# A change to a kernel

A Trainium2 kernel in raw Bass. Each change is traced through the code before it is run; then its result is given, and at the end why.

## The inputs

From the reference program:

~~~python
kernel_name = 'mk_conv_preact_d2_conv_nhwc256_r4_9e721c'
~~~

The reference program's inputs, by name, type and shape:

~~~text
x: float32 [8, 32, 32, 64]
L0_conv_wg: float32 [3, 3, 64]
L0_conv_wg1: float32 [3, 3, 64]
L0_conv_g_gamma: float32 [64]
L0_conv_g_beta: float32 [64]
L0_conv_g_mean: float32 [64]
L0_conv_g_var: float32 [64]
L0_conv_g1_gamma: float32 [64]
L0_conv_g1_beta: float32 [64]
L0_conv_g1_mean: float32 [64]
L0_conv_g1_var: float32 [64]
L0_conv_out_gamma: float32 [64]
L0_conv_out_beta: float32 [64]
L0_conv_out_mean: float32 [64]
L0_conv_out_var: float32 [64]
L1_conv_w_offset: float32 [3, 3, 64, 27]
L1_conv_b_offset: float32 [27]
L1_conv_filt: float32 [64, 64, 3, 3]
~~~

## The kernel

This version passes the check below. Parts that the changes do not touch are left out, as marked.

~~~python
import concourse.bass as bass
from concourse import mybir
from contextlib import ExitStack
import numpy as np
B, H, W, C = 8, 32, 32, 64
P = 128
UNITS = B
SIDES = P // H
WS = W // SIDES
WC = WS * C
GROUP_SIZE = 2
GROUPS = C // GROUP_SIZE
K2 = 9
OFFS = 3 * K2
DT, BN_EPS, GN_EPS = 0.2, 0.001, 1e-05
STEPS = 5
NDIR = 5
LO = 2
TY = TX = H + LO + 1
ENTRY = 4 * C
ENTRIES = B * TY * TX
CLIP_LOW, CLIP_HIGH = -float(LO), H + 0.5
ROUND = 1.5 * 2.0 ** 23
PAIRS = WS // 2
LEFT, RIGHT = PAIRS, PAIRS + 1
SLOTS = PAIRS + 2
ROW_ORDER = (1, 0, 2)
COLS = 4
GROUPS_U = WS // COLS
TAP_PAIRS = (K2 + 1) // 2
PARTS = ((0, 4), (4, TAP_PAIRS))
NB = 5
RING = 4
UNUSED = 8
TABLE_DMAS = 2 * SIDES
NAMES = ("eye", "prev", "next", "diff", "diff2", "diff_in_left", "diff_at_left", "diff_in_right", "diff_at_right",
         "smooth", "smooth_neg", "smooth_neg_in_left", "smooth_neg_at_left", "smooth_in_right", "smooth_at_right",
         "minus", "prev_neg", "halo", "to_above", "to_below")
PLACE = {name: i * P for i, name in enumerate(NAMES)}
C_MASK = len(NAMES) * P
C_BASE = C_MASK + C
C_ALL = C_BASE + WS * 2 * K2
CONST_PARTS = ((0, PLACE["diff"]), (PLACE["diff"], PLACE["smooth"]), (PLACE["smooth"], PLACE["minus"]),
               (PLACE["minus"], C_MASK), (C_MASK, C_ALL))
EYE, DIFF, SMOOTH, SHIFTS, PLACES = range(len(CONST_PARTS))
TAPS, BN_VALUES = 2 * 3 * 4, 4 * 3
LAST = B * WS - 1
SIDES_OF_C = P // C
LAST_TAPS = ((0, 6), (6, 8))
FAR_TAPS = (1, 1, 1, 1, 1, 1, 1, 1)
# ... lines 51 to 57 stand in the diff
AT_Y = 3 * C + 2 * WC + H
AT_RIGHT, AT_BELOW = (C, AT_Y), (AT_Y, C)
AT_LEFT, AT_ABOVE = (2 * C + WC, AT_Y + WC), (AT_Y + WC, 2 * C + WC)
AT_OWN = AT_Y + 2 * WC + H
PROD_ALL = AT_OWN + WC
DVE_PIECES = """
rows1+0 mean1+0 bnpa+0 rowsq1+0 bnpb+0 var1+0 bnpc+0 shw+0 scale1+0 dif+0 cells+0 edges1+0 bnout+0 den+0 diff+0
force+0 dgx+0 coefx+0 dgy+0 px0+0 coefy+0 py0+0 vown+0 prod0+0 seed1+0 px1+0 py1+0 prod1+0 seed2+0 px2+0 py2+0
prod2+0 seed3+0 px3+0 py3+0 prod3+0 seed4+0 px4+0 py4+0 prod4+0 rows1+1 mean1+1 rows2+0 final+0 mean2+0 rowsq2+0
var2+0 scale2+0 rowsq1+1 edges2+0 samp0+0 var1+1 scale1+1 samp1+0 edges1+1 samp2+0 rowc+0 den+1 diff+1 dgx+1
force+1 coefx+1 dgy+1 coefy+1 px0+1 py0+1 vown+1 prod0+1 seed1+1 coef0+1 rows1+2 px1+1 py1+1 prod1+1 px2+1
seed2+1 mult@0 py2+1 prod2+1 seed3+1 px3+1 py3+1 prod3+1 mult@1 px4+1 seed4+1 py4+1 prod4+1 mult@2 rows2+1
final+1 mult@3 mean2+1 mean1+2 rowsq2+1 rowsq1+2 var2+1 scale2+1 var1+2 edges2+1 add@0 scale1+2 samp1+1 mult@4
edges1+2 samp2+1 rowc+1 mult@5 den+2 mult@6 diff+2 dgx+2 force+2 mult@7 coefx+2 dgy+2 coefy+2 px0+2 py0+2 vown+2
prod0+2 seed1+2 coef0+2 mult@8 px1+2 py1+2 prod1+2 px2+2 seed2+2 py2+2 prod2+2 seed3+2 rows1+3 px3+2 add@1 py3+2
prod3+2 mult@9 px4+2 seed4+2 py4+2 prod4+2 mult@10 rows2+2 final+2 mult@11 mean2+2 mean1+3 rowsq2+2 rowsq1+3
var2+2 scale2+2 var1+3 edges2+2 add@2 scale1+3 samp1+2 mult@12 edges1+3 samp2+2 rowc+2 mult@13 den+3 mult@14
diff+3 dgx+3 force+3 mult@15 coefx+3 dgy+3 coefy+3 px0+3 py0+3 vown+3 prod0+3 seed1+3 coef0+3 mult@16 px1+3
py1+3 prod1+3 px2+3 seed2+3 py2+3 prod2+3 seed3+3 rows1+4 px3+3 add@3 py3+3 prod3+3 mult@17 px4+3 seed4+3 py4+3
prod4+3 mult@18 rows2+3 final+3 mult@19 mean2+3 mean1+4 rowsq2+3 rowsq1+4 var2+3 scale2+3 var1+4 edges2+3 add@4
scale1+4 samp1+3 mult@20 edges1+4 samp2+3 rowc+3 mult@21 den+4 mult@22 diff+4 dgx+4 force+4 mult@23 coefx+4
dgy+4 coefy+4 px0+4 py0+4 vown+4 prod0+4 seed1+4 coef0+4 mult@24 px1+4 py1+4 prod1+4 px2+4 seed2+4 py2+4 prod2+4
seed3+4 rows1+5 px3+4 add@5 py3+4 prod3+4 mult@25 px4+4 seed4+4 py4+4 prod4+4 mult@26 rows2+4 final+4 mult@27
mean2+4 mean1+5 rowsq2+4 rowsq1+5 var2+4 scale2+4 var1+5 edges2+4 add@6 scale1+5 samp1+4 mult@28 edges1+5
samp2+4 rowc+4 mult@29 den+5 mult@30 diff+5 dgx+5 force+5 mult@31 coefx+5 dgy+5 coefy+5 px0+5 py0+5 vown+5
prod0+5 seed1+5 coef0+5 mult@32 px1+5 py1+5 prod1+5 px2+5 seed2+5 py2+5 prod2+5 seed3+5 rows1+6 px3+5 add@7
py3+5 prod3+5 mult@33 px4+5 seed4+5 py4+5 prod4+5 mult@34 rows2+5 final+5 mult@35 mean2+5 mean1+6 rowsq2+5
rowsq1+6 var2+5 scale2+5 var1+6 edges2+5 add@8 scale1+6 samp1+5 mult@36 edges1+6 samp2+5 rowc+5 mult@37 den+6
mult@38 diff+6 dgx+6 force+6 mult@39 coefx+6 dgy+6 coefy+6 px0+6 py0+6 vown+6 prod0+6 seed1+6 coef0+6 mult@40
px1+6 py1+6 prod1+6 px2+6 seed2+6 py2+6 prod2+6 seed3+6 rows1+7 px3+6 add@9 py3+6 prod3+6 mult@41 px4+6 seed4+6
py4+6 prod4+6 mult@42 rows2+6 final+6 mult@43 mean2+6 mean1+7 rowsq2+6 rowsq1+7 var2+6 scale2+6 var1+7 edges2+6
add@10 scale1+7 samp1+6 mult@44 edges1+7 samp2+6 rowc+6 mult@45 den+7 mult@46 diff+7 dgx+7 force+7 mult@47
coefx+7 dgy+7 coefy+7 px0+7 py0+7 vown+7 prod0+7 seed1+7 coef0+7 mult@48 px1+7 py1+7 prod1+7 px2+7 seed2+7 py2+7
prod2+7 seed3+7 px3+7 add@11 py3+7 prod3+7 mult@49 px4+7 seed4+7 py4+7 prod4+7 mult@50 rows2+7 final+7 mult@51
mean2+7 rowsq2+7 var2+7 scale2+7 edges2+7 mult@52 add@12 samp1+7 samp2+7 rowc+7 mult@53 mult@54 mult@55 mult@56
add@13 mult@57 mult@58 mult@59 add@14 mult@60 mult@61 mult@62 mult@63 add@15"""
ACT_PIECES = """
squares1+0 root1+0 biasc+0 cb1+0 main1+0 gxs+0 cb0+0 gys+0 log+0 exp+0 dcopy+0 c0+0 gate0+0 pcopy+0 init+0
gate1+0 edgec+0 tF+0 tL+0 tR+0 tC+0 tB+0 tU+0 tO+0 relu+0 squares1+1 squares2+0 root2+0 haloc+0 main2+0 sides+0
root1+1 sig+0 main1+1 cb0+1 gys+1 gxs+1 log+1 gate0+1 cb1+1 exp+1 dcopy+1 c0+1 gate1+1 pcopy+1 edgec+1 tR+1 tL+1
tU+1 tB+1 tO+1 tF+1 tC+1 copy0@0 copy1@0 copy0@1 relu+1 copy1@1 copy0@2 copy1@2 squares2+1 squares1+2 root2+1
copy0@3 haloc+1 copy1@3 main2+1 root1+2 main1+2 sig+1 cb0+2 gxs+2 copy0@4 gys+2 copy1@4 log+2 gate0+2 cb1+2
exp+2 copy0@5 dcopy+2 c0+2 copy1@5 gate1+2 pcopy+2 copy0@6 edgec+2 copy1@6 tR+2 copy0@7 tL+2 tU+2 tB+2 tO+2 tF+2
copy1@7 tC+2 copy0@8 copy1@8 copy0@9 relu+2 copy1@9 copy0@10 copy1@10 squares2+2 squares1+3 root2+2 copy0@11
haloc+2 copy1@11 main2+2 root1+3 main1+3 sig+2 cb0+3 gxs+3 copy0@12 gys+3 copy1@12 log+3 gate0+3 cb1+3 exp+3
copy0@13 dcopy+3 c0+3 copy1@13 gate1+3 pcopy+3 copy0@14 edgec+3 copy1@14 tR+3 copy0@15 tL+3 tU+3 tB+3 tO+3 tF+3
# ... lines 104 to 123 left out
halo+0 turn2+0 warm1+0 offa+0 sq1+1 off+0 turn+1 gy+1 row+0 conv0a+1 gx+1 conv0b+1 conv0+1 init+1 conv1a+1
conv1b+1 conv1+1 edge+1 own+1 fR+1 stx0+1 sty0+1 fL+1 fU+1 sto0+1 fB+1 stx1+1 fO+1 sty1+1 fF+1 sto1+1 fC+1
sum1+2 stx2+1 flip0@0 sty2+1 sto2+1 flip1@0 stx3+1 sty3+1 filt@0 sto3+1 flip0@1 stx4+1 sty4+1 sto4+1 flip1@1
back+1 filt@1 flip0@2 sum2+1 flip1@2 filt@2 sq2+1 flip0@3 sq1+2 halo+1 flip1@3 turn2+1 filt@3 off+1 turn+2 gx+2
# ... lines 128 to 130 left out
stx4+2 sty4+2 sto4+2 flip1@9 back+2 filt@9 flip0@10 sum2+2 flip1@10 filt@10 sq2+2 flip0@11 sq1+3 halo+2 flip1@11
# ... lines 132 to 135 left out
sum2+3 flip1@18 filt@18 sq2+3 flip0@19 sq1+4 halo+3 flip1@19 turn2+3 filt@19 off+3 turn+4 gx+4 init+4 row+3
# ... lines 137 to 139 left out
stx4+4 sty4+4 sto4+4 flip1@25 back+4 filt@25 flip0@26 sum2+4 flip1@26 filt@26 sq2+4 flip0@27 sq1+5 halo+4
# ... lines 141 to 144 left out
sum2+5 flip1@34 filt@34 sq2+5 flip0@35 sq1+6 halo+5 flip1@35 turn2+5 filt@35 off+5 turn+6 gx+6 init+6 row+5
# ... lines 146 to 148 left out
stx4+6 sty4+6 sto4+6 flip1@41 back+6 filt@41 flip0@42 sum2+6 flip1@42 filt@42 sq2+6 flip0@43 sq1+7 halo+6
# ... lines 150 to 153 left out
flip1@50 filt@50 sq2+7 flip0@51 halo+7 flip1@51 turn2+7 filt@51 off+7 flip0@52 row+7 flip1@52 filt@52 flip0@53
# ... lines 155 to 161 left out
FILLS = {"sum1": [("sum1", 0, "dve", "mean1")],
# ... lines 163 to 179 left out
         "halo": [("halo", 3, "act", "haloc")],
# ... lines 181 to 194 left out
EMPTIED = {}
for engine, order in (("act", ACT_ORDER), ("dve", DVE_ORDER)):
    when = {piece: n for n, piece in enumerate(order)}
    mine = sorted((when[f[4], f[0]], n) for n, f in enumerate(PLAN) if f[3] == engine)
    for count, (_, n) in enumerate(mine):
        EMPTIED[PLAN[n][:2]] = (engine, count + 1)
def build_program(nc, x_in, taps_in, offw_in, filt_in, offb_in, const_in, out_dram):
# ... lines 202 to 204 left out
    table_y = table.rearrange("(b y x) e -> b y x e", b=B, y=TY)
    with ExitStack() as ctx:
        def sb(name, shape, dt=f32):
            return ctx.enter_context(nc.sbuf_tensor(name, shape, dt))
        def sem(name):
            return ctx.enter_context(nc.semaphore(name))
# ... lines 211 to 242 left out
        force = sb("force", [P, WC])
        edge = sb("edge", [P, 2 * C])
        sum_x, dif_x = c0[:, 0:WC - 2 * C], force[:, 0:WC - 2 * C]
        coef = sb("coef", [P, NDIR, WC])
        coef_T = sb("coef_T", [P, NDIR + 2, WC])
        c0_T, force_T = coef_T[:, NDIR, :], coef_T[:, NDIR + 1, :]
        prod = sb("prod", [P, PROD_ALL])
        image_sums = [sb(f"image_sums{i}", [P, GROUPS]) for i in range(2)]
        out_sum = sb("out_sum", [P, 1])
        out_sums = sb("out_sums", [P, C])
        row_squares = [sb(f"row_squares{i}", [P, GROUPS]) for i in (1, 2)]
        gve = [sb(f"gve{i}", [P, GROUPS]) for i in (1, 2)]
        grstd = [sb(f"grstd{i}", [P, GROUPS]) for i in (1, 2)]
        gtmp = [sb(f"gtmp{i}", [P, GROUPS]) for i in (1, 2)]
        scalars = sb("scalars", [P, 4])
        one, b_const, log_const, minus_one = (scalars[:, i:i + 1] for i in range(4))
        unused = sb("unused", [P, UNUSED])
        pos = sb("pos", [P, WS * 2 * K2])
        low = sb("low", [P, WS * 2 * K2])
        entries = sb("entries", [P, WS * K2])
        mask = sb("mask", [P, WS * K2])
        bottom = sb("bottom", [P, WS * K2])
        top = sb("top", [P, WS * K2])
        corner_w = sb("corner_w", [P, 2, WS, K2 * 4])
        index = sb("index", [P, UNITS * WS * K2], u32)
        pixels = sb("pixels", [P, NB, K2, ENTRY])
        own_0, own_x = pixels[:, 0, 0:2, :], pixels[:, 1, 0:2, :]
        far_pixels = sb("far_pixels", [P, 2, FAR_MOST, ENTRY])
        far_at = sb("far_at", [FAR_MOST, 2, P], u32)
        weighted = sb("weighted", [P, 2, 4, 2 * TAP_PAIRS, C])
        sampled_T = sb("sampled_T", [P, 2, TAP_PAIRS * P])
        banks = ctx.enter_context(nc.psum_tensor("banks", [P, 8, WC], f32))
        a_sq, b_sq, p_ps = banks[:, 0, :], banks[:, 1, :], banks[:, 5, :]
        dp, delta = b_sq, b_sq
        turned = banks[:, 4, :]
        out_ps = [banks[:, 6, k * COLS * C:(k + 1) * COLS * C] for k in range(2)]
        per_group_w = COLS * 4 * K2
        weights_now = [banks[:, 7, k * per_group_w:(k + 1) * per_group_w] for k in range(2)]
        rstd_ps = [banks[:, 7, 2 * per_group_w + i * GROUPS:2 * per_group_w + (i + 1) * GROUPS] for i in (0, 1)]
        s_const = [sem(f"const_in{i}") for i in range(len(CONST_PARTS))]
        s_taps, s_offw, s_filt, s_offb = (
            sem(n) for n in ("taps_in", "offw_in", "filt_in", "offb_in"))
        s_x = [sem(f"x_in{u}") for u in range(UNITS)]
        s_ones = sem("ones_set")
        s_scalars = sem("scalars_set")
        s_setup = sem("zeros_set")
# ... lines 289 to 294 stand in the diff
        s_bn_out = sem("bn_of_output_ready")
        s_shift_w = sem("shift_w_ready")
        s_preset_bank = sem("bank_written_once")
        s_bias = sem("bias_ready")
        s_preset = [sem(f"gate{g}_bank_preset") for g in (0, 1)]
        s_dif = sem("differences_ready")
        s_first = sem("first_own_factor_ready")
        s_full = sem("bank_full")
        s_act = sem("bank_emptied_by_act")
        s_dve = sem("bank_emptied_by_dve")
        s_rows = [[sem(f"row_{what}{i}_ready") for i in (1, 2)] for what in ("sums", "squares")]
        s_square = [sem(f"squares{i}_ready") for i in (1, 2)]
        s_sd = [sem(f"sd{i}_ready") for i in (1, 2)]
        s_xn = sem("xn_ready")
        s_b = sem("squared_gx_ready")
        s_a_sq = sem("squared_gy_ready")
        s_t = sem("t_ready")
        s_seed = sem("reciprocal_seed_ready")
        s_p = sem("p_ready")
        s_dp = sem("d_ready")
        s_p_ps = sem("p_in_psum")
        s_main_rows = sem("moved_rows_ready")
        s_edge_rows = sem("moved_edge_rows_ready")
        s_d = sem("d_copied")
        s_c0 = sem("c0_ready")
        s_edge = sem("edge_ready")
        s_coef = sem("coefficients_ready")
        s_force = sem("force_ready")
        s_pool_own = sem("own_sums_of_image_0_by_step")
        s_own = sem("own_sums_of_image_0_ready")
        s_own_coef = sem("own_coefficient_of_image_0_ready")
        s_gated = sem("gates_times_d_ready")
        s_init = sem("h_set")
        s_seeded = sem("target_seeded")
        s_prod = sem("products_ready")
        s_h = sem("h_ready")
        s_y = sem("y_scaled")
        s_back = sem("y_turned_back")
        s_layer = sem("layer_added")
        s_xn2 = sem("xn2_ready")
        s_pos = sem("positions_read")
        s_index = sem("index_ready")
        s_corners = sem("corner_weights_ready")
        s_pixels = [sem(f"pixels_in{j}") for j in range(NB)]
        s_last = [sem(f"last_pixels_in{j}") for j in range(1, len(LAST_TAPS))]
        s_far = [sem(f"far_pixels_in{u}") for u in range(UNITS)]
# ... lines 341 to 352 left out
        def wc(a):
            return a.rearrange("p (w c) -> p w c", c=C)
        def bank(u, what):
            return banks[:, PLAN[AT[u, what]][2], :]
        def full(u, what):
            return AT[u, what] + 1
        def emptied(u, what):
            engine, count = EMPTIED[u, what]
            return {"act": s_act, "dve": s_dve}[engine], count
        def turned_free(engine, u, what):
            if u:
                engine.wait_ge(s_full, full(u - 1, {"1": "conv1", "2": "off"}[what[-1]]))
        def per_group(a, cols):
            return a.unsqueeze(1).unsqueeze(3).to_broadcast([P, cols, GROUPS, GROUP_SIZE])
        def grouped(a):
            return a.rearrange("p (w g j) -> p w g j", g=GROUPS, j=GROUP_SIZE)
        def every_col(a, cols):
            return a.unsqueeze(1).to_broadcast([P, cols, a.shape[1]])
        def target(m):
            return banks[:, (2, 3)[m % 2], :]
        def source(m):
            return banks[:, (3, 2)[m % 2], :]
        def xn2_own():
            return xn2[:, 1:WS + 1, :].rearrange("p w c -> p (w c)")
        def rows(a):
            return a.rearrange("p (w h) -> p w h", h=H)
        EDGE = slice(H, 2 * P - H)
        EDGE_T = slice(LEFT * P + H, (RIGHT + 1) * P - H)
        def shifted_rows(dst, src, dh):
            if dh == 0:
                return dst[:, :, 1:H], src[:, :, 0:H - 1]
            if dh == 2:
                return dst[:, :, 0:H - 1], src[:, :, 1:H]
            return dst, src
        def load_side(engine, u, i):
            engine.dma_start(x1[u][i * H:(i + 1) * H, :],
                             x_in[u * H:(u + 1) * H, i * WC:(i + 1) * WC]).then_inc(s_x[u], 16)
        def store_sides(engine, u, first, cols, sides):
            for s in sides:
                at = s * WC + first * C
                engine.dma_start(out_dram[u * H:(u + 1) * H, at:at + cols * C],
                                 x1[u][s * H:(s + 1) * H, first * C:(first + cols) * C]).then_inc(s_store, 16)
        def write_side(engine, u, s):
            count = WS + 1 if s == 0 else WS
            side = xn2[s * H:(s + 1) * H, WS + 1 - count:WS + 1, :]
            pairs = bass.AP(tensor=side.tensor, offset=side.offset,
# ... lines 399 to 406 stand in the diff
                a, b = CONST_PARTS[i]
                sp.dma_start(const[:, a:b], const_in[:, a:b]).then_inc(s_const[i], 16)
            for i in (0, 1):
                load_side(sp, 0, i)
            sp.dma_start(taps[:, :], taps_in).then_inc(s_taps, 16)
            load_const(EYE)
            load_const(DIFF)
            load_const(SMOOTH)
            load_const(PLACES)
            load_const(SHIFTS)
            sp.dma_start(off_w[:, :, :].rearrange("p a c -> p (a c)"), offw_in).then_inc(s_offw, 16)
            sp.dma_start(off_b[:, :], offb_in.to_broadcast([P, OFFS])).then_inc(s_offb, 16)
            sp.dma_start(filt[:, :, :].rearrange("p k f -> p (k f)"), filt_in).then_inc(s_filt, 16)
            for u in range(1, RING):
                for i in range(SIDES):
                    load_side(sp, u, i)
            sp.wait_ge(s_zeros, 1)
            zeros = corner_w[0:TY, :, :, :].rearrange("p t w k -> p (t w k)")[:, 0:ENTRY].unsqueeze(1)
            inner = slice(LO, TY - 2)
            for b in range(B):
                for edge_rows in (slice(0, LO), slice(TY - 2, TY)):
                    sp.dma_start(table_y[b, edge_rows, :, :].rearrange("y x e -> x y e"),
                                 zeros.to_broadcast([TX, 2, ENTRY])).then_inc(s_cleared, 16)
                sp.dma_start(table_y[b, inner, 0:TX:TX - 1, :],
                             zeros[0:TY - LO - 2, :, :].to_broadcast([TY - LO - 2, 2, ENTRY])).then_inc(s_cleared, 16)
            def write_table(u):
                sp.wait_ge(*emptied(u, "halo"))
                if u == 0:
                    sp.wait_ge(s_cleared, 16 * 3 * B)
                for side in range(SIDES) if u else TABLE_SP:
# ... lines 437 to 443 stand in the diff
                for n in range(first, last, FAR_LOADED):
                    tap, p = divmod(n, P)
                    _, at = nc.values_load_multi_w_load_instructions(
                        far_at[tap:tap + 1, u % 2, p:p + FAR_LOADED], engines=(mybir.EngineType.SP,), min_val=0,
                        max_val=(ENTRIES - 1) * 4 * ENTRY, skip_runtime_bounds_check_because="positions are clipped")
                    for i in range(FAR_LOADED):
                        sp.dma_start(far_pixels[p + i:p + i + 1, u % 2, tap, :].bitcast(u8),
                                     table_bytes[bass.ds(at[i], 4 * ENTRY)]).then_inc(s_far[u], 16)
            write_table(0)
            fetch_far(0, 0, FAR_TAPS[0] * P)
            for u in range(UNITS):
                if u + 1 < UNITS:
                    write_table(u + 1)
                    fetch_far(u + 1, 0, FAR_FIRST)
                for g in range(GROUPS_U):
                    if g and u + 1 < UNITS:
                        fetch_far(u + 1, FAR_FIRST, FAR_TAPS[u + 1] * P)
                    sp.wait_ge(s_x2, u * GROUPS_U + g + 1)
                    done = (u, g) == (UNITS - 1, GROUPS_U - 1)
                    store_sides(sp, u, g * COLS, COLS - 1 if done else COLS, range(SIDES))
                    if g == 0 and RING <= u + RING - 1 < UNITS:
                        sp.wait_ge(s_store, 16 * SIDES * (u * GROUPS_U + 1))
                        for i in range(SIDES):
                            load_side(sp, u + RING - 1, i)
            sp.wait_ge(s_x2, UNITS * GROUPS_U + 1)
            store_sides(sp, UNITS - 1, WS - 1, 1, (0, 1))
            sp.wait_ge(s_store, 16 * SIDES * (UNITS * GROUPS_U + 1))
        def gathered(col):
            return K2 - (FAR_TAPS[col // WS] if col % WS == FAR_W else 0)
        def arrived(col, k):
            if col == LAST:
                for i, (a, b) in enumerate(LAST_TAPS[1:]):
                    if a <= k < b:
                        return s_last[i]
            return s_pixels[col % NB]
        own_0 = own_0.rearrange("p a (w c) -> p (a w) c", c=C)
        own_x = own_x.rearrange("p a (w c) -> p (a w) c", c=C)
        @block.gpsimd
        def _(pool):
            def first_own_sums():
                gx, gy = wc(gates[:, 0, :]), wc(gates[:, 1, :])
                pool.wait_ge(*emptied(0, "conv0"))
                pool.tensor_tensor(own_x[:, 1:WS - 1, :], gx[:, 2:WS, :], gx[:, 0:WS - 2, :], ALU.subtract).then_inc(s_pool_own, 1)
                pool.wait_ge(*emptied(0, "conv1"))
                pool.tensor_tensor(own_0[:, :, 1:C - 1], gy[:, :, 2:C], gy[:, :, 0:C - 2], ALU.subtract).then_inc(s_pool_own, 1)
                pool.tensor_tensor(own_0[:, :, 0:1], gy[:, :, 1:2], gy[:, :, C - 1:C], ALU.subtract).then_inc(s_pool_own, 1)
                pool.tensor_tensor(own_0[:, :, C - 1:C], gy[:, :, 0:1], gy[:, :, C - 2:C - 1], ALU.subtract).then_inc(s_pool_own, 1)
                pool.wait_ge(s_pool_own, 4)
                pool.tensor_tensor(own_0[:, 1:WS - 1, :], own_0[:, 1:WS - 1, :], own_x[:, 1:WS - 1, :], ALU.add).then_inc(s_own, 1)
                pool.wait_ge(*emptied(0, "own"))
                pool.wait_ge(s_d, 1)
                pool.tensor_tensor(coef[:, OWN, :], own_0.rearrange("p w c -> p (w c)"), d_arr[:, :], ALU.mult)\
                    .then_inc(s_own_coef, 1)
            pool.memset(corner_w[:, :, :, :].rearrange("p t w k -> p (t w k)")[:, 0:ENTRY], 0.0).then_inc(s_zeros, 1)
            for tile, value in ((one, 1.0), (b_const, 3.5), (log_const, -0.4), (minus_one, -1.0)):
                ins = pool.memset(tile, value)
            ins.then_inc(s_scalars, 1)
            pool.memset(xT[:, :, :, :].rearrange("p i d n -> p (i d n)"), 0.0)
            pool.memset(xn2[:, 0, :], 0.0)
            for at in (0, C + WC, 2 * C + 2 * WC):
# ... lines 504 to 511 stand in the diff
                    if col == FIRST_COLS:
                        pool.wait_ge(s_index, 2)
                    if col >= NB:
                        pool.wait_ge(s_weighted, col - NB + 1)
                    for k in range(gathered(col)):
                        at = col * K2 + k
                        pool.indirect_dma_start(
                            out=pixels[:, col % NB, k, :], out_offset=None, in_=table[0:(u + 1) * TY * TX, :],
                            in_offset=bass.IndirectOffsetOnAxis(ap=index[:, at:at + 1], axis=0),
                        ).then_inc(arrived(col, k), 16)
        @block.vector
        def _(dve):
            steps = [0]
            def seq(ins):
                steps[0] += 1
                ins.then_inc(s_v, 1)
                dve.wait_ge(s_v, steps[0])
            def rows_by_group(dst, data):
                return dve.tensor_reduce(dst, data.rearrange("p (w g j) -> p g w j", g=GROUPS, j=GROUP_SIZE), AX.XY, ALU.add)
            def sum_rows(u):
                dve.wait_ge(s_x[u], 16 * SIDES)
                if u >= 2:
                    dve.wait_ge(s_full, full(u - 2, "sum2"))
                rows_by_group(image_sums[u % 2][:, :], x1[u][:, :]).then_inc(s_rows[0][0], 1)
            def sum_output(u):
                dve.wait_ge(s_y, u + 1)
                if u:
                    dve.wait_ge(s_full, full(u - 1, "sum2"))
                seq(dve.tensor_reduce(out_sum[:, :], y_T, AX.X, ALU.add))
                dve.tensor_scalar(out_sums[:, :], same_c, out_sum[:, 0:1], None, ALU.mult).then_inc(s_rows[0][1], 1)
            def sum_squares(u, which):
                dve.wait_ge(s_square[which - 1], u + 1)
                rows_by_group(row_squares[which - 1][:, :], squares[which - 1][:, :]).then_inc(s_rows[1][which - 1], 1)
            def centre(u, which):
                i = which - 1
                if u:
                    dve.wait_ge((s_xn, s_xn2)[i], u)
                if which == 2:
                    dve.wait_ge(s_layer, u + 1)
                dve.wait_ge(s_full, full(u, f"sum{which}"))
                dve.tensor_tensor(grouped(xc[i][:, :]), grouped(x1[u][:, :]),
                                  per_group(bank(u, f"sum{which}")[:, 0:GROUPS], WS), ALU.subtract).then_inc(s_dve, 1)
            def variance(u, which):
                dve.wait_ge(s_full, full(u, f"sq{which}"))
                dve.tensor_scalar(gve[which - 1][:, :], bank(u, f"sq{which}")[:, 0:GROUPS], GN_EPS, None, ALU.add)\
# ... lines 557 to 629 left out
            def gate_term(u, i):
                dve.wait_ge(*emptied(u, f"conv{i}"))
# ... lines 632 to 662 left out
            def first_rims():
# ... lines 664 to 668 left out
                dve.wait_ge(*emptied(0, "own"))
# ... lines 670 to 691 left out
            def seed(u, m):
                n = u * STEPS + m
                dve.wait_ge(s_c0, u + 1)
                if m % 2 == 0:
                    dve.wait_ge(*emptied(u, "tC"))
# ... lines 697 to 700 left out
                if m % 2 == 0:
                    dve.wait_ge(*emptied(u, "tF"))
                seq(dve.tensor_tensor(target(m), (c0[:, :], c0_T)[1 - m % 2], target(m), ALU.mult))
                dve.tensor_tensor(target(m), (force[:, :], force_T)[1 - m % 2], target(m), ALU.add).then_inc(s_seeded, 1)
            def products_x(u, m):
# ... lines 706 to 708 left out
                else:
                    dve.wait_ge(s_init, u + 1)
                    dve.wait_ge(s_edge, u + 1)
                    dve.wait_ge(*emptied(u, "edge"))
                    if u == 0:
                        dve.wait_ge(s_setup, 1)
                if m % 2:
                    for what in "RL":
                        dve.wait_ge(*emptied(u, "t" + what))
# ... lines 718 to 727 left out
            def products_y(u, m):
# ... lines 729 to 732 left out
                if odd:
                    for what in "UB":
                        dve.wait_ge(*emptied(u, "t" + what))
# ... lines 736 to 744 left out
            def own_product(u, m):
# ... lines 746 to 751 left out
                if m % 2:
                    dve.wait_ge(*emptied(u, "tO"))
# ... lines 754 to 762 left out
            def positions(u, what, first, last):
# ... lines 764 to 783 left out
                dve.tensor_scalar(index[:, at + first * K2:at + last * K2], entry, float(u * TY * TX + LO * TX + LO), None,
# ... lines 785 to 793 left out
            def corner_weights(u):
                dy, dx = wo(ps)[:, :, 0:K2], wo(ps)[:, :, K2:2 * K2]
                corner = corner_w[:, u % 2, :, :].rearrange("p w (k j) -> p w k j", j=4)
                dve.wait_ge(*emptied(u, "off"))
                if u == 0:
                    dve.wait_ge(s_cleared, 16 * 3 * B)
# ... lines 800 to 825 left out
                for a, b in LAST_TAPS if col == LAST else ((0, gathered(col)),):
                    if a == 0:
                        dve.wait_ge(s_pixels[col % NB], 16 * (sum(map(gathered, range(col % NB, col, NB))) + b))
                    else:
                        dve.wait_ge(arrived(col, a), 16 * (b - a))
                        add_columns(u, WS - COLS, COLS - 1)
                    weigh(col, weights, a, b, pixels[:, col % NB, a:b, :]).then_inc(s_weighted, 1)
            def weigh(col, weights, a, b, entries):
                return dve.tensor_tensor(weighted[:, col % 2, :, a:b, :].rearrange("p q k c -> p k q c"),
                                         entries.rearrange("p k (q c) -> p k q c", c=C),
                                         weights[:, a:b, :].unsqueeze(3).to_broadcast([P, b - a, 4, C]), ALU.mult)
            set_constants()
            for name, n in DVE_ORDER:
                if name == "mean1":
                    centre(n, 1)
                elif name == "rows1":
                    sum_rows(n)
                elif name == "rows2":
                    sum_output(n)
                elif name in ("rowsq1", "rowsq2"):
                    sum_squares(n, int(name[-1]))
                elif name == "bnpa":
                    bn_scales()
                elif name == "bnpb":
                    bn_shifts()
                elif name == "bnpc":
                    gate_taps()
                elif name == "shw":
                    gate_shifts()
                elif name == "cells":
                    conv_weights()
                elif name == "bnout":
                    output_shift()
                elif name == "dif":
                    differences()
                elif name == "mean2":
                    centre(n, 2)
                elif name == "var1":
                    variance(n, 1)
                elif name == "var2":
                    variance(n, 2)
                elif name == "scale1":
                    if n:
                        dve.wait_ge(s_init, n)
                        dve.wait_ge(s_force, n)
# ... lines 871 to 877 stand in the diff
                elif name == "den":
                    dve.wait_ge(s_b, n + 1)
                    dve.wait_ge(s_a_sq, n + 1)
                    dve.scalar_tensor_tensor(t_arr, a_sq, 1.4, t_arr, ALU.add, ALU.mult).then_inc(s_t, 1)
                elif name == "diff":
                    diffusion(n)
                elif name == "force":
                    force_term(n)
                elif name in ("dgx", "dgy"):
                    gate_term(n, ("dgx", "dgy").index(name))
                elif name == "coefx":
                    coefficients_x(n)
                elif name == "coefy":
                    coefficients_y(n)
                elif name == "coef0":
                    own_coefficient(n)
                elif name[:-1] == "seed":
                    seed(n, int(name[-1]))
                elif name == "vown":
                    first_own_factor(n)
                elif name[:-1] == "px":
                    products_x(n, int(name[-1]))
                elif name[:-1] == "py":
                    products_y(n, int(name[-1]))
                elif name[:-1] == "prod":
                    own_product(n, int(name[-1]))
                elif name == "final":
                    final_add(n)
                elif name == "samp0":
                    positions(n, "offa", 0, FIRST_COLS)
                elif name == "samp1":
                    positions(n, "off", 0 if n else FIRST_COLS, WS)
                elif name == "samp2":
                    corner_weights(n)
                elif name == "rowc":
                    far_addresses(n)
                elif name == "mult":
                    multiply(n)
                elif name == "add":
                    u, g = divmod(n, GROUPS_U)
                    if n == LAST // COLS:
                        add_columns(u, WS - 1, 1)
                    else:
                        add_columns(u, g * COLS, COLS)
        @block.scalar
        def _(act):
# ... lines 924 to 937 left out
            def squares_of(u, which):
                act.wait_ge(*emptied(u, f"sum{which}"))
                act.activation(squares[which - 1][:, :], xc[which - 1][:, :], ACT.Square).then_inc(s_square[which - 1], 1)
            def norm_root(u, which):
                act.wait_ge(*emptied(u, f"sq{which}"))
# ... lines 943 to 955 left out
            def preset_gate(u, g):
# ... lines 957 to 959 left out
                else:
                    act.wait_ge(*emptied(u, ("main1", "conv0")[g]))
# ... lines 962 to 987 left out
            for name, n in ACT_ORDER:
# ... lines 989 to 1009 left out
                elif name in ("gate0", "gate1"):
                    gate_half(n, int(name[-1]))
                elif name == "dcopy":
                    act.wait_ge(s_dp, n + 1)
                    act.activation(d_arr[:, :], dp, ACT.Copy).then_inc(s_d, 1)
                elif name == "c0":
                    act.wait_ge(s_d, n + 1)
                    if n:
                        act.wait_ge(s_seeded, n * (STEPS - 1))
                    else:
                        act.wait_ge(s_full, full(n, "gy"))
                    act.activation(c0[:, :], d_arr[:, :], ACT.Identity, bias=minus_one, scale=5.0).then_inc(s_c0, 1)
                elif name == "pcopy":
                    act.wait_ge(*emptied(n, "conv1" if n else "conv0"))
                    act.wait_ge(s_p, n + 1)
                    act.activation(p_ps, p_arr[:, :], ACT.Copy).then_inc(s_p_ps, 1)
                elif name == "edgec":
                    act.wait_ge(s_full, full(n, "edge"))
                    act.activation(coef[:, TO_RIGHT, WC - C:WC], bank(n, "edge")[:, 0:C], ACT.Copy)
                    act.activation(coef[:, TO_LEFT, 0:C], bank(n, "edge")[:, C:2 * C], ACT.Copy).then_inc(s_act, 1)
                elif name == "biasc":
                    act.wait_ge(s_full, full(0, "bias"))
                    act.activation(bias[:, :, :].rearrange("p g c -> p (g c)"), bank(0, "bias")[:, 0:2 * C], ACT.Copy)\
                       .then_inc(s_act, 1)
                    act.wait_ge(*emptied(0, "bias"))
                    act.activation(unused[:, 0:1], one, ACT.Copy).then_inc(s_bias, 1)
                elif name == "init":
                    act.wait_ge(s_xn, 1)
                    act.wait_ge(s_preset_bank, 1)
                    act.activation(source(0), xn[:, :], ACT.Copy).then_inc(s_init, 1)
                elif name in ("cb0", "cb1"):
                    preset_gate(n, int(name[-1]))
                elif name[0] == "t":
                    turned_coefficient(n, name[1])
                elif name == "relu":
                    normed_output(n)
                elif name == "haloc":
                    act.wait_ge(s_full, full(n, "halo"))
                    act.activation(xn2[:, WS + 1, :], bank(n, "halo")[:, 0:C], ACT.Copy).then_inc(s_act, 1)
                elif name == "sig":
                    act.wait_ge(s_pos, n + 2)
                    for what, a, b in (("off", 0, WS),) if n else (("offa", 0, FIRST_COLS), ("off", FIRST_COLS, WS)):
                        z = bank(n, what)[:, a * OFFS:b * OFFS].rearrange("p (w o) -> p w o", o=OFFS)
                        act.activation(mask[:, a * K2:b * K2].rearrange("p (w k) -> p w k", k=K2), z[:, :, 2 * K2:OFFS],
                                       ACT.Sigmoid).then_inc(s_act, 1)
                    prepare()
# ... lines 1056 to 1064 stand in the diff
            store_sides(act, UNITS - 1, WS - 1, 1, (2, 3))
        @block.tensor
        def _(pe):
            def wait_bank_empty(u, what):
                n = AT[u, what]
                before = [f for f in PLAN[:n] if f[2] == PLAN[n][2]]
                if before and before[-1][3]:
                    pe.wait_ge(*emptied(*before[-1][:2]))
            def mm(dst, lhsT, rhs, start=False, stop=False):
                return pe.matmul(dst, lhsT, rhs, start=start, stop=stop, skip_group_check=True)
            def flip(dst, data, moved, start=True, stop=True):
                return pe.matmul(dst, data, moved, start=start, stop=stop, is_transpose=True, skip_group_check=True)
            def group_sum(u, what, *sums):
                wait_bank_empty(u, what)
                for i, by_group in enumerate(sums):
                    ins = mm(bank(u, what)[:, 0:GROUPS], ones[:, :], by_group, i == 0, i == len(sums) - 1)
                ins.then_inc(s_full, 1)
            def turn(u, main, edges, src):
                wait_bank_empty(u, main)
                for i in range(PAIRS):
                    ins = flip(bank(u, main)[:, i * P:(i + 1) * P], src[:, i * P:(i + 1) * P], eye, i == 0)
                ins.then_inc(s_full, 1)
                wait_bank_empty(u, edges)
                flip(bank(u, edges)[:, 0:P], src[:, (PAIRS - 1) * P:PAIRS * P], M["prev"])
                flip(bank(u, edges)[:, P:2 * P], src[:, 0:P], M["next"]).then_inc(s_full, 1)
            x, last = xn[:, :], WC - C
            inner = slice(C, WC - C)
            def first_gradient_x(u):
                wait_bank_empty(u, "gx")
                pe.wait_ge(s_dif, 2)
                dst = bank(u, "gx")
                mm(dst[:, inner], M["smooth"], dif_x, True)
                mm(dst[:, 0:C], M["smooth"], x[:, C:2 * C])
                mm(dst[:, last:], M["smooth_neg"], x[:, last - C:last])
                mm(dst[:, 0:C], M["smooth_neg_in_left"], x[:, last:])
                mm(dst[:, 0:C], M["smooth_neg_at_left"], x[:, C:2 * C])
                mm(dst[:, last:], M["smooth_in_right"], x[:, 0:C])
                mm(dst[:, last:], M["smooth_at_right"], x[:, last - C:last], stop=True).then_inc(s_full, 1)
            def first_gradient_y(u):
                wait_bank_empty(u, "gy")
                dst = bank(u, "gy")
                mm(dst, M["diff2"], x, True)
                mm(dst[:, 0:C], M["diff"], x[:, C:2 * C])
                mm(dst[:, last:], M["diff"], x[:, last - C:last])
                mm(dst[:, 0:C], M["diff_in_left"], x[:, last:])
                mm(dst[:, 0:C], M["diff_at_left"], x[:, C:2 * C])
# ... lines 1111 to 1146 left out
            def moved_rows(u, which, i):
                if i < 2:
                    order = [p for p in DVE_ORDER if p[0] in ("edges1", "edges2")]
                    pe.wait_ge(s_edge_rows, 2 * order.index((f"edges{which}", u)) + i + 1)
                    order = [p for p in ACT_ORDER if p[0] in ("main1", "main2")]
                    pe.wait_ge(s_main_rows, 2 * order.index((f"main{which}", u)) + i + 1)
                else:
                    pe.wait_ge(*emptied(u, f"edges{which}"))
                    pe.wait_ge(*emptied(u, f"main{which}"))
# ... lines 1156 to 1173 left out
            def own_rims(u):
                pe.wait_ge(s_gated, 2 * u + 2)
                pe.wait_ge(s_force, u + 1)
                pe.wait_ge(*emptied(u, "conv0"))
# ... lines 1178 to 1182 left out
            def own_sums(u):
                pe.wait_ge(s_gated, 2 * u + 2)
                pe.wait_ge(s_force, u + 1)
                pe.wait_ge(*emptied(u, "conv0"))
                pe.wait_ge(*emptied(u, "conv1"))
# ... lines 1188 to 1200 left out
            def turn_coefficient(u, what):
                if what in "RL":
                    pe.wait_ge(*emptied(u, "edge"))
                elif what in "UB":
                    pe.wait_ge(s_coef, u + 1)
                elif what == "O":
                    if u:
                        pe.wait_ge(*emptied(u, "own"))
# ... lines 1209 to 1229 left out
            def step_x(u, m):
# ... lines 1231 to 1234 left out
                elif u:
                    pe.wait_ge(*emptied(u - 1, "row"))
# ... lines 1237 to 1256 left out
            def first_force(m):
                pe.wait_ge(s_seeded, m)
                if m % 2:
                    pe.wait_ge(*emptied(0, "tF"))
# ... lines 1261 to 1308 left out
            for name, n in PE_ORDER:
                if name == "sum1":
# ... lines 1311 to 1317 left out
                    if n == 0:
                        pe.wait_ge(s_x[0], 16 * SIDES)
# ... lines 1320 to 1350 left out
                elif name == "init":
                    pe.wait_ge(*emptied(n - 1, "off"))
# ... lines 1353 to 1379 left out
                elif name == "halo":
                    pe.wait_ge(s_xn2, n + 1)
                    wait_bank_empty(n, "halo")
                    mm(bank(n, "halo")[:, 0:C], M["halo"], xn2[:, 1, :], True, True).then_inc(s_full, 1)
# ... lines 1384 to 1399 left out
def constants():
    p = np.arange(P)
    h, side = p % H, p // H
    row_of, row_to = h[:, None], h[None, :]
    side_of, side_to = side[:, None], side[None, :]
# ... lines 1405 to 1411 left out
    at_left, at_right = same_side & (side_to == 0), same_side & (side_to == SIDES - 1)
    prev = same_row & (side_of == (side_to - 1) % SIDES)
    nxt = same_row & (side_of == (side_to + 1) % SIDES)
    same_parity = (p // C)[:, None] == (p // C)[None, :]
    channel_of, channel_to = (p % C)[:, None], (p % C)[None, :]
    m = {"to_below": same_parity & (channel_to == (channel_of - 1) % C),
         "to_above": same_parity & (channel_to == (channel_of + 1) % C),
         "eye": np.eye(P), "minus": -np.eye(P),
         "prev": prev, "next": nxt, "prev_neg": -prev.astype(np.float32), "halo": same_row & in_right,
# ... lines 1421 to 1433 left out
    base[:, :, K2:] = (side[:, None, None] * WS + np.arange(WS)[None, :, None]) - 1 + (k % 3)[None, None, :]
# ... lines 1435 to 1447 left out
def kernel(x, L0_conv_wg, L0_conv_wg1, L0_conv_g_gamma, L0_conv_g_beta, L0_conv_g_mean, L0_conv_g_var,
# ... lines 1449 to 1457 left out
    arrays = {
        "x_in": np.ascontiguousarray(np.asarray(x).reshape(B * H, W * C)),
# ... lines 1460 to 1468 left out
    out = nc.dram_tensor("out_dram", [B * H, W * C], mybir.dt.float32, kind="ExternalOutput").ap()
    build_program(nc, *args, out)
    r = run_bass_kernel_spmd(nc, [arrays], core_ids=[0])
    return r.results[0]["out_dram"].reshape(B, H, W, C)
~~~

## The check

Each version is built for the chip and then run in the instruction-level simulator with its race detector on. The run must end, and the outputs must be finite and agree with the reference within bounds. A version can fail by a data race, a semaphore race, a deadlock, NaN or inf, wrong values, a read of memory that it has not written, or a refusal by the build. The simulator fills memory that was never written with NaN and refuses most reads of bytes that still belong to an earlier tile.

## Change 1, to the kernel above

~~~diff
--- before.py
+++ after.py
@@ -51,7 +51,7 @@
 FAR_W, FAR_MOST = WS - 1, max(FAR_TAPS)
 FAR_LOADED, FAR_FIRST = 16, 32
 FIRST_COLS = 2
-TABLE_SP = (0, 1, 2)
+TABLE_SP, TABLE_ACT, TABLE_POOL = (0, 1), (2,), (3,)
 WARM_UP = (6, 4, 6)
 OWN, TO_RIGHT, TO_BELOW, TO_LEFT, TO_ABOVE = range(NDIR)
 TURNED_COEF = {"O": OWN, "R": TO_LEFT, "U": TO_BELOW, "L": TO_RIGHT, "B": TO_ABOVE, "C": NDIR, "F": NDIR + 1}
@@ -289,6 +289,7 @@
         s_zeros = sem("zeros_ready")
         s_cleared = sem("table_cleared")
         s_table = sem("table_written")
+        s_table_pool = [sem(f"table_of_image_0_written_by_pool{k}") for k in range(2 * len(TABLE_POOL))]
         s_conv_w = sem("conv_w_ready")
         s_gate_ve = sem("gate_bn_var_eps_ready")
         s_gate_sd = sem("gate_bn_sd_ready")
@@ -399,8 +400,13 @@
                             ap=[list(side.ap[0]), [C, count], [1, 2 * C]])
             at = LO + (s + 1) * WS - count
             for k in range(2):
+                signal = s_table_pool[2 * TABLE_POOL.index(s) + k] if (u, s) in [(0, side) for side in TABLE_POOL] else s_table
                 engine.dma_start(table_y[u, LO - k:LO - k + H, at:at + count,
-                                         k * 2 * C:(k + 1) * 2 * C], pairs).then_inc(s_table, 16)
+                                         k * 2 * C:(k + 1) * 2 * C], pairs).then_inc(signal, 16)
+        def table_written(engine, u):
+            engine.wait_ge(s_table, 16 * (TABLE_DMAS * (u + 1) - len(s_table_pool)))
+            for signal in s_table_pool:
+                engine.wait_ge(signal, 16)
         @block.sync
         def _(sp):
             def load_const(i):
@@ -437,7 +443,7 @@
                     write_side(sp, u, side)
             def fetch_far(u, first, last):
                 if first == 0:
-                    sp.wait_ge(s_table, 16 * TABLE_DMAS * (u + 1))
+                    table_written(sp, u)
                     sp.wait_ge(*emptied(u, "row"))
                     if u >= 2:
                         sp.wait_ge(s_weighted, (u - 1) * WS)
@@ -504,8 +510,12 @@
                 pool.memset(prod[:, at:at + C], 0.0)
             pool.memset(weighted[:, :, :, K2, :], 0.0).then_inc(s_setup, 1)
             first_own_sums()
+            pool.wait_ge(*emptied(0, "halo"))
+            pool.wait_ge(s_cleared, 16 * 3 * B)
+            for side in TABLE_POOL:
+                write_side(pool, 0, side)
             for u in range(UNITS):
-                pool.wait_ge(s_table, 16 * TABLE_DMAS * (u + 1))
+                table_written(pool, u)
                 pool.wait_ge(s_index, u + 2 if u else 1)
                 for w in range(WS):
                     col = u * WS + w
@@ -871,7 +881,7 @@
                     scale(n, 1, grouped(xn[:, :])).then_inc(s_xn, 1)
                 elif name == "scale2":
                     if n:
-                        dve.wait_ge(s_table, 16 * TABLE_DMAS * n)
+                        dve.wait_ge(s_table, 16 * (TABLE_DMAS * n - len(s_table_pool)))
                     scale(n, 2, grouped(xn2_own())).then_inc(s_xn2, 1)
                 elif name in ("edges1", "edges2"):
                     turned_edges(n, name)
@@ -1056,9 +1066,8 @@
                 elif name == "sides":
                     act.wait_ge(*emptied(n, "halo"))
                     act.wait_ge(s_cleared, 16 * 3 * B)
-                    for side in range(SIDES):
-                        if side not in TABLE_SP:
-                            write_side(act, n, side)
+                    for side in TABLE_ACT:
+                        write_side(act, n, side)
                 elif name in ("copy0", "copy1"):
                     copy_part(n, int(name[-1]))
             act.wait_ge(s_x2, UNITS * GROUPS_U + 1)
~~~

### Trace

1. The diff, in order.
 - `TABLE_SP` shrinks from (0, 1, 2) to (0, 1); `TABLE_ACT` = (2,) and `TABLE_POOL` = (3,) are new.
 - `s_table_pool` adds two semaphores.
 - `write_side` picks its signal per DMA, and `table_written` replaces the single wait on `s_table`.
 - `fetch_far` on SP waits through `table_written`.
 - Pool waits on the halo and on `s_cleared`, issues side 3 of image 0, then uses `table_written` per image.
 - `scale2` on DVE lowers its threshold by two DMAs.
 - ACT's `sides` issues side 2 only.
 The buffers touched are `xn2` in SBUF and `table` in DRAM.

2. Coverage of the table. P = 128 and H = 32 give SIDES = 4, and TABLE_DMAS = 8. Image 0: SP takes sides 0 and 1, ACT side 2, Pool side 3, so each side is written once. Images 1 to 7: `range(SIDES) if u else TABLE_SP` gives SP all four. `sides+0` is the ACT piece for image 0. Nothing is lost or doubled.

3. The signal expression. `side` in `write_side` is an AP, but the list comprehension binds its own `side`, so the list is [(0, 3)]. For (0, 3) the index is 0, giving `s_table_pool[0]` for k=0 and `[1]` for k=1. For (1, 3) and later it is `s_table`. `[sem(...) for k in range(2)]` has exactly two entries. The right-hand side compares plain integers, so no AP comparison happens. `write_side` runs inside the engine blocks, after `s_table_pool` exists.

4. Counts. Image 0 puts 6 DMAs on `s_table`: 96. `table_written(_, 0)` asks 16*(8-2) = 96 and 16 on each pool semaphore. Image 1 adds 8: 224, and the wait asks 16*(16-2) = 224. Image 7: 6 + 56 = 62 DMAs, 992, and 16*(64-2) = 992. All thresholds are reachable and mean every DMA so far. The pool semaphores stay at 16, so later images pass them.

5. Can increments of image 1 fill the 96 before image 0 is whole? SP's `write_table(1)` waits for `emptied(1, "halo")`. That is ACT's `haloc+1`, which waits for PE's `halo+1`, which waits `s_xn2` >= 2. `scale2+1` makes that increment after `s_table` >= 96. So no image 1 increment exists before the six are complete. The same chain holds for n = 2 (224) and n = 7 (16*(56-2) = 864 = 6 + 48 DMAs). The Trainium skill's warning about two DMAs in flight sharing a semaphore is met, because each wait takes the full total of what can be in flight. SWDGE increments never mix with HWDGE ones on one semaphore.

6. Does `scale2+1` overwrite `xn2` while Pool's side 3 DMAs still read it? The threshold 96 no longer covers those two DMAs, and `xn2_own()` includes partitions 96 to 127, so another path is needed. DVE_PIECES has `mult@0` after `px2+1 seed2+1`, and `mult@1`, `mult@2`, `mult@3` all before `scale2+1`. For column 0 DVE waits `s_pixels[0]` >= 16*(0 + gathered(0)); WS = 8, FAR_W = 7, so that is 9 gathers, 144. Pool issues those gathers only after `table_written(pool, 0)`, which waits 16 on both pool semaphores. Column 5, the next user of `s_pixels[0]`, waits `s_weighted` >= 1, so the 144 cannot be met by others. Chain: side 3 read complete, Pool's wait, gathers, DVE's wait, `scale2+1`. Ordered.

7. The halo column. Side 3 has count 8, starts at column 1 and reads 2*C per step, so it touches columns 1 to 9, with WS+1 = 9 the halo column. `haloc+1` rewrites column 9 only after PE's `halo+1`, which follows `scale2+1` by `s_xn2`, hence step 6 covers this too. On the producing side Pool waits `emptied(0, "halo")`, the `haloc+0` increment of `s_act`; `haloc+0` followed `s_full` from `halo+0`, which waited `s_xn2` >= 1. Both the own columns and the halo are written before the read. Column 0, memset by Pool, is outside side 3.

8. DRAM overlaps. `at` = 2 + 4*8 - 8 = 26, columns 26 to 33. Side 2 takes 18 to 25. The cleared columns are 0 and 34. For k = 1 the rows start at 1, inside the cleared rows 0 and 1, and `pool.wait_ge(s_cleared, 384)` orders them: 3 clear DMAs per image over 8 images is 24*16 = 384. The two k halves take different bytes of an entry. Readers are the gathers and the `fetch_far` loads on SP, which wait through `table_written`, so Pool's side is complete for both. At u >= 1 the gather's `table[0:(u+1)*TY*TX]` includes image 0, already covered.

9. Can Pool's new waits close a cycle? They sit after `first_own_sums` and before the gathers. `haloc+0` depends on PE `halo+0` and DVE `scale2+0`; the printed DVE order places `scale2+0` before any `mult`, so no gather is needed for it. `s_cleared` depends on SP and `s_zeros`, which Pool raises first. SP's `write_table(0)` needs no Pool DMA, and only then does `fetch_far(0, ...)` wait for Pool. ACT's side 2 waits on its own earlier `haloc+0` and on `s_cleared`. No loop.

10. Legality. The Pool DMA is SBUF to DRAM, with 32 partitions in dim 0, later dims inside the row and overlapping source reads; the Trainium skill's DMA page allows a source to repeat, and SWDGE does plain copies. Each DMA has 32*8 = 256 runs of 512 bytes, modest beside the gathers' descriptors. Destination elements are distinct. The source memory is not PSUM. Two more semaphores keep the total below the 256 on the core, of which some are reserved, by the printed declarations.

11. Is the ACT side 2 read protected? It increments `s_table`, inside the six of 96 that DVE waits on directly. The remaining users of `s_table` in unprinted lines, if any, cannot be checked.

12. Weighing. The riskiest access is `scale2+1` writing partitions 96 to 127 of `xn2` against Pool's two DMAs; it is closed by `mult@0` waiting on `s_pixels[0]` together with Pool's `table_written(pool, 0)` ahead of the gathers. Counts, coverage and progress agree. The forecast is that the version passes.

Verdict before the run: it passes the check (chance of passing: 91 in 100).

### Result

The version passed the check. It also gave the right result on a Trainium2 chip.

## Why change 1 passed

A near version deadlocked:

~~~text
DeadlockException: Deadlock detected!
simulate(): machine quiescent with 7 timeline(s) still parked — deadlock:
  Core 0: SP waits for ACT, ACT waits for PE, PE waits for DVE, DVE waits for SP.
  Core 0: SP is stuck at I-503 (DMACopy, kernel.py:404): bank_emptied_by_act (Sem137) is 27 and must be >= 28. ACT I-7425 (Activation, kernel.py:1058) would add 1, but ACT is stuck at it; 86 more instructions would add to it.
  Core 0: ACT is stuck at I-7425 (Activation, kernel.py:1058): bank_full (Sem136) is 47 and must be >= 48. PE I-9050 (Matmult, kernel.py:1083) would add 1, but comes 1 instruction after I-9049, where PE is stuck; 146 more instructions would add to it.
[cut]
~~~

From that version to this one:

~~~diff
--- before.py
+++ after.py
@@ -882,5 +882,5 @@
                 elif name == "scale2":
                     if n:
-                        dve.wait_ge(s_table, 16 * TABLE_DMAS * n)
+                        dve.wait_ge(s_table, 16 * (TABLE_DMAS * n - len(s_table_pool)))
                     scale(n, 2, grouped(xn2_own())).then_inc(s_xn2, 1)
                 elif name in ("edges1", "edges2"):
~~~

Two orders had to hold at `scale2+1`: its wait must be reachable, and `xn2` must not be overwritten while Pool's side 3 DMAs read it.

Image 0 now adds only six DMAs to `s_table`, 96, since two signal `s_table_pool`. The line `dve.wait_ge(s_table, 16 * (TABLE_DMAS * n - len(s_table_pool)))` asks 96 at n = 1. The near version asked 128. The missing 32 could come only from image 1, whose writes wait for its halo, which waits for `scale2+1` itself.

Its message shows this ring. SP is stuck at the `DMACopy` in `write_side`, needing `bank_emptied_by_act` 28; ACT needs `bank_full` 48 at an Activation, by the code `haloc+1`; PE waits for DVE, DVE for SP. The PE and DVE waits are cut: likely `s_xn2` and the 128.

The lower threshold no longer covers Pool's DMAs. `mult@0` precedes `scale2+1` and waits for 144 on `s_pixels[0]`; Pool issues those gathers only after `table_written(pool, 0)` has seen 16 on both pool semaphores. The rule comes from the code: a threshold must count only increments that can arrive before the wait. The skill's DMA page adds that only the full 16 per DMA means its data landed.

The trace in hindsight. Steps 4 to 6 decided it: 96 is what image 0 supplies, image 1 cannot supply more before `scale2+1`, and `mult@0` orders Pool's reads. Recounted: 6 * 16 = 96, 14 * 16 = 224, 62 * 16 = 992, gathers 9 * 16 = 144, clears 24 * 16 = 384, side 3 at table columns 26 to 33. Step 10's semaphore total rests partly on left-out lines, and step 11 leaves unprinted uses of `s_table` open; the result settles both for this version, with the chip run also giving the right values. The trace did not work out the old threshold's 128, though step 5 holds the chain that makes it unreachable.

To carry over. When some DMAs of a shared count move to their own semaphores, recount every wait on the old one against what can arrive before it, then find what else orders the moved DMAs before their source is overwritten.
